# A change to a kernel

A Trainium2 kernel in Tile. Each change is traced through the code before it is run; then its result is given, and at the end why.

## The inputs

From the reference program:

~~~python
kernel_name = 'mk_flamingo_gated_d4_seqx_r4_3bc28d'
~~~

The reference program's inputs, by name, type and shape:

~~~text
x: float32 [16, 112, 256]
ctx_1024: float32 [16, 375, 256]
mask_Bx1xSxS2_ik1: int32 [16, 1, 112, 375]
mask_BxSxS2_ff0: float32 [16, 112, 375]
g_xattn: float32 [4]
g_ffn: float32 [4]
L0_xattn_wq: float32 [256, 256]
L0_xattn_wk: float32 [256, 256]
L0_xattn_wv: float32 [256, 256]
L0_xattn_wo: float32 [256, 256]
L0_xattn_bo: float32 [256]
L0_ffn_gate_w: float32 [8, 256]
L0_ffn_gate_b: float32 [8]
L0_ffn_expert_w: float32 [8, 256, 256]
L0_ffn_expert_b: float32 [8, 256]
L1_xattn_wq: float32 [256, 256]
L1_xattn_wk: float32 [256, 256]
L1_xattn_wv: float32 [256, 256]
L1_xattn_wo: float32 [256, 256]
L1_xattn_bq: float32 [256]
L1_xattn_bk: float32 [256]
L1_xattn_bv: float32 [256]
L1_xattn_bo: float32 [256]
L1_ffn_gate_w: float32 [8, 256]
L1_ffn_gate_b: float32 [8]
L1_ffn_expert_w: float32 [8, 256, 256]
L1_ffn_expert_b: float32 [8, 256]
L2_xattn_wq: float32 [256, 256]
L2_xattn_bq: float32 [256]
L2_xattn_wk: float32 [256, 256]
L2_xattn_bk: float32 [256]
L2_xattn_wv: float32 [256, 256]
L2_xattn_bv: float32 [256]
L2_xattn_wo: float32 [256, 256]
L2_xattn_bo: float32 [256]
L2_ffn_w1: float32 [8, 256, 1024]
L2_ffn_b1: float32 [8, 1024]
L2_ffn_w2: float32 [8, 1024, 256]
L2_ffn_b2: float32 [8, 256]
L3_xattn_Wq: float32 [256, 256]
L3_xattn_Wk: float32 [256, 256]
L3_xattn_Wv: float32 [256, 256]
L3_ffn_w_gate: float32 [704, 256]
L3_ffn_w_up: float32 [704, 256]
L3_ffn_w_down: float32 [256, 704]
~~~

## The kernel

This version passes the check below. Parts that the changes do not touch are left out, as marked.

~~~python
from contextlib import ExitStack
import numpy as np
import concourse.bass as bass
import concourse.tile as tile
from concourse import mybir
from concourse._compat import with_exitstack
from concourse.masks import make_identity
# ... lines 8 to 13 stand in the diff
PSUM = bass.MemoryType.PSUM
B, S, D, T = 16, 112, 256, 375
H, HD = 16, 16
E = 8
FF = 1024
FI = 704
P = 128
G = 4
NG = B // G
GS = G * S
TC = 125
NT = T // TC
IC = 88
NIC = FI // IC
QB = 16
EPS = 1e-5
BIG = 1.0e30
SIGN = 0x80000000
@with_exitstack
def tile_gated_xattn_stack(ctx: ExitStack, tc: tile.TileContext, a: dict, out: bass.AP):
    nc = tc.nc
    const = ctx.enter_context(tc.tile_pool(name="const", bufs=1))
    wpool = ctx.enter_context(tc.tile_pool(name="weights", bufs=2))
    big = ctx.enter_context(tc.tile_pool(name="big", bufs=2))
    act = ctx.enter_context(tc.tile_pool(name="act", bufs=2))
# ... lines 39 to 46 stand in the diff
        return psB.tile([P, 512], F32, tag="bank", name=name)
    x = []
    for g in range(NG):
        xg = const.tile([S, G, D], F32, tag=f"x{g}", name=f"x{g}")
        nc.sync.dma_start(xg, a["x"][g * G : (g + 1) * G].rearrange("b s d -> s b d"))
        x.append(xg)
    ident = const.tile([P, P], F32, tag="ident", name="ident")
    make_identity(nc, ident)
    half = const.tile([P, 1], F32, tag="half", name="half")
    nc.gpsimd.memset(half, -0.5)
    halves = half.to_broadcast([P, G])
    hmask = const.tile([P, 2], F32, tag="hmask", name="hmask")
    nc.scalar.dma_start(hmask, a["head_mask"])
    rank = const.tile([S, E], F32, tag="rank", name="rank")
    for e in range(E):
        nc.gpsimd.memset(rank[:, e : e + 1], float(E - e))
    ranks = rank[:, None, :].to_broadcast([S, G, E])
    graw = const.tile([P, 8], F32, tag="graw", name="graw")
    nc.scalar.dma_start(graw[:, 0:4], a["g_xattn"].partition_broadcast(P))
    nc.scalar.dma_start(graw[:, 4:8], a["g_ffn"].partition_broadcast(P))
    gate = const.tile([P, 8], F32, tag="gate", name="gate")
# ... lines 68 to 76 stand in the diff
        return t
    def load_row(name, tag, n):
        t = wpool.tile([P, n], F32, tag=tag, name=f"r_{name}")
        nc.scalar.dma_start(t, a[name].partition_broadcast(P))
        return t
    def attn_weights(layer):
        L = f"L{layer}_xattn_"
        w = {}
        for n in ("wq", "wk", "wv", "wo")[: 3 if layer == 3 else 4]:
            w[n] = load(wpool, L + n, [P, 2, D], n)
        for n in ("bq", "bk"):
            if L + n in a:
                w[n] = load(wpool, L + n, [P, 2], n, nc.scalar)
        for n in ("bv", "bo"):
            if L + n in a:
                w[n] = load_row(L + n, n, D)
        return w
    w_next = attn_weights(0)
    ctxT = []
    for g in range(NG):
        cg = ctxp.tile([P, 2, G * T], F32, tag=f"ctx{g}", name=f"ctx{g}")
        nc.sync.dma_start(cg, a["ctx"][:, :, g * G * T : (g + 1) * G * T])
        ctxT.append(cg)
    def layernorm(g, nm):
        st = small.tile([S, G, 6], F32, tag="st", name=f"st_{nm}")
        mv = small.tile([S, G, 2], F32, tag="mv", name=f"mv_{nm}")
        for j in range(G):
            nc.vector.bn_stats(st[:, j, :], x[g][:, j, :])
            nc.vector.bn_aggr(mv[:, j, :], st[:, j, :])
        neg = small.tile([S, G], F32, tag="neg", name=f"neg_{nm}")
        nc.gpsimd.tensor_scalar(neg, mv[:, :, 0], -1.0, None, ALU.mult)
        var = small.tile([S, G], F32, tag="var", name=f"var_{nm}")
        nc.gpsimd.tensor_scalar(var, mv[:, :, 1], EPS, None, ALU.add)
        rstd = small.tile([S, G], F32, tag="rstd", name=f"rstd_{nm}")
        nc.gpsimd.tensor_tensor(rstd, var, halves[:S], ALU.pow)
        xn = act.tile([S, G, D], F32, tag="xn", name=f"xn_{nm}")
        for j in range(G):
            nc.gpsimd.tensor_scalar(
                xn[:, j, :], x[g][:, j, :], neg[:, j : j + 1], rstd[:, j : j + 1], ALU.add, ALU.mult
            )
        return xn
    def transposed(xn, nm):
        xT = act.tile([P, 2, GS], F32, tag="xT", name=f"xT_{nm}")
        for k in range(2):
            pt = bank(f"pt_{nm}_{k}")
            for j in range(G):
                nc.tensor.transpose(pt[:, j * S : (j + 1) * S], xn[:, j, k * P : (k + 1) * P], ident[:S, :S])
            if k == 0:
                nc.scalar.copy(xT[:, k, :], pt[:, :GS])
            else:
                nc.vector.tensor_copy(xT[:, k, :], pt[:, :GS])
        return xT
    def gated_row(row, col, nm):
        r = small.tile([S, D], F32, tag="grow", name=f"grow_{nm}", bufs=2)
        nc.gpsimd.tensor_scalar(r, row[:S], gate[:S, col : col + 1], None, ALU.mult)
        return r
    def project(ps, w, c, rhs, n):
        for k in range(2):
            nc.tensor.matmul(
# ... lines 136 to 142 stand in the diff
            if "bk" in w:
                nc.scalar.activation(kT[:, c, :], pk[:, :T], AF.Identity, bias=w["bk"][:, c : c + 1])
            else:
                nc.scalar.copy(kT[:, c, :], pk[:, :T])
        return kT
    def values(w, rhs, t, nm):
        pv = bank(f"pv_{nm}_{t}")
        for k in range(2):
            nc.tensor.matmul(
# ... lines 152 to 267 stand in the diff
            m = small.tile([S, G], F32, tag="tm", name=f"tm_{nm}_{i}")
            nc.vector.tensor_reduce(m, v, AX.X, ALU.max)
            eq = small.tile([S, G, E], F32, tag="teq", name=f"teq_{nm}_{i}")
            nc.vector.tensor_tensor(eq, v, m[:, :, None].to_broadcast([S, G, E]), ALU.is_equal)
            nc.vector.tensor_tensor(eq, eq, ranks, ALU.mult)
            f = small.tile([S, G], F32, tag="tf", name=f"tf_{nm}_{i}")
            nc.vector.tensor_reduce(f, eq, AX.X, ALU.max)
            oh = small.tile([S, G, E], F32, tag="toh", name=f"toh_{nm}_{i}")
            nc.vector.tensor_tensor(oh, ranks, f[:, :, None].to_broadcast([S, G, E]), ALU.is_equal)
            picked.append(oh)
            if i == 0:
                v2 = small.tile([S, G, E], F32, tag="tv", name=f"tv_{nm}")
                nc.vector.scalar_tensor_tensor(v2, oh, -BIG, v, ALU.mult, ALU.add)
                v = v2
        keep = small.tile([S, G, E], F32, tag="keep", name=f"keep_{nm}")
        nc.vector.tensor_tensor(keep, picked[0], picked[1], ALU.add)
        return keep
    def over_experts(t):
        return t[:, :, None].to_broadcast([S, G, E])
    def moe(layer):
        L = f"L{layer}_ffn_"
# ... lines 289 to 293 left out
        for g in range(NG):
            nm = f"m{layer}_{g}"
            xT = transposed(layernorm(g, nm), nm)
# ... lines 297 to 321 left out
            sm = small.tile([S, G], F32, tag="gs", name=f"gs_{nm}")
# ... lines 323 to 334 left out
            for j in range(G):
                xb = x[g][:, j, :]
                for q in range(2):
                    pe = wide(f"pe_{nm}_{j}_{q}")
                    for n in range(2):
                        c0 = (2 * q + n) * 512
                        for k in range(2):
                            nc.tensor.matmul(
                                pe[:S, n, :],
                                xT[:, k, j * S : (j + 1) * S],
# ... lines 345 to 348 left out
                    for i in range(4):
                        e = 4 * q + i
                        o0 = (i % 2) * D
                        nc.vector.scalar_tensor_tensor(
                            xb, pe[:S, i // 2, o0 : o0 + D], gt[:, j, e : e + 1], xb, ALU.mult, ALU.add
                        )
                pb = bank(f"pb_{nm}_{j}")
                nc.tensor.matmul(pb[:S, :D], gT[:, j * S : (j + 1) * S], eb, start=True, stop=True)
                nc.vector.tensor_tensor(xb, pb[:S, :D], xb, ALU.add)
    def expert_choice_ffn(pool):
        b1 = load(wpool, "L2_ffn_b1", [P, E, FF // P], "b1", nc.scalar)
        gcol = gate[:S, 6:7]
        NF = FF // P
        for g in range(NG):
            nm = f"f2_{g}"
            xT = transposed(layernorm(g, nm), nm)
            for q in range(2):
                e = 2 * g + q
                w12 = big.tile([P, 2, 2 * FF], F32, tag="big", name=f"w12_{e}")
                w1 = w12[:, 0, :].rearrange("p (k f) -> p k f", k=2)
                w2 = w12[:, 1, :].rearrange("p (c d) -> p c d", c=NF)
                nc.sync.dma_start(w1, a["L2_ffn_w1"][e])
                nc.sync.dma_start(w2, a["L2_ffn_w2"][e])
# ... lines 372 to 378 stand in the diff
                        nc.tensor.matmul(
                            ph[:, : 2 * S],
                            w1[:, k, f * P : (f + 1) * P],
                            xT[:, k, q * 2 * S : (q + 1) * 2 * S],
                            start=(k == 0),
                            stop=(k == 1),
                        )
                    nc.scalar.activation(hT[:, f, :], ph[:, : 2 * S], AF.Gelu_apprx_tanh, bias=b1[:, e, f : f + 1])
                for i in range(2):
                    xb = x[g][:, 2 * q + i, :]
                    nc.gpsimd.tensor_tensor(xb, xb, brow, ALU.add)
                    py = bank(f"py_{nm}_{e}_{i}")
                    for f in range(NF):
                        nc.tensor.matmul(
                            py[:S, :D],
                            hT[:, f, i * S : (i + 1) * S],
                            w2[:, f, :],
                            start=(f == 0),
                            stop=(f == NF - 1),
                        )
                    nc.vector.scalar_tensor_tensor(xb, py[:S, :D], gcol, xb, ALU.mult, ALU.add)
    def one_head_attention(pool, w):
        gcol = gate[:S, 3:4]
# ... lines 402 to 408 stand in the diff
                nc.vector.tensor_copy(qT[:, c, 0, :], pq[:, :GS])
            for j in range(G):
                b = g * G + j
                nb = f"3_{b}"
                rhs = ctxT[g][:, :, j * T : (j + 1) * T]
                mask = pool.tile([S, T], F32, tag="upper", name=f"mask_{nb}")
                nc.sync.dma_start(mask, a["mask_BxSxS2_ff0"][b])
                kT = keys(pool, w, rhs, nb)
                v = pool.tile([TC, NT, D], F32, tag="sm", name=f"v_{nb}")
                for t in range(NT):
                    pv = values(w, rhs, t, nb)
                    nc.vector.tensor_copy(v[:, t, :], pv[:TC, :D])
                ps = bank(f"ps_{nb}")
                for c in range(2):
                    nc.tensor.matmul(
                        ps[:S, :T], qT[:, c, 0, j * S : (j + 1) * S], kT[:, c, :], start=(c == 0), stop=(c == 1)
                    )
                sm = pool.tile([S, 2, T], F32, tag="ex", name=f"sm_{nb}", bufs=3)
                nc.vector.scalar_tensor_tensor(sm[:, 0, :], ps[:S, :T], D**-0.5, mask, ALU.mult, ALU.add)
                nmax = small.tile([S, 2], F32, tag="nmax", name=f"nmax_{nb}")
                nc.vector.tensor_reduce(nmax[:, 0:1], sm[:, 0, :], AX.X, ALU.max, negate=True)
                ex = pool.tile([S, 2, T], F32, tag="ex", name=f"ex_{nb}", bufs=3)
                rs = small.tile([S, H], F32, tag="rs", name=f"rs_{nb}")
                nc.scalar.activation(ex[:, 0, :], sm[:, 0, :], AF.Exp, bias=nmax[:, 0:1], accum_out=rs[:, 0:1])
                pt = bank(f"pe_{nb}")
                for t in range(NT):
                    nc.tensor.transpose(pt[:TC, t * S : (t + 1) * S], ex[:, 0, t * TC : (t + 1) * TC], ident[:S, :S])
                exT = pool.tile([TC, NT, S], F32, tag="exT", name=f"exT_{nb}", bufs=4)
                nc.scalar.copy(exT, pt[:TC, : NT * S].rearrange("t (c s) -> t c s", s=S))
                po = bank(f"po_{nb}")
                for t in range(NT):
                    nc.tensor.matmul(po[:S, :D], exT[:, t, :], v[:, t, :], start=(t == 0), stop=(t == NT - 1))
                ri = small.tile([S, H], F32, tag="ri", name=f"ri_{nb}")
                nc.vector.reciprocal(ri[:, 0:1], rs[:, 0:1])
                nc.vector.tensor_scalar(ri[:, 0:1], ri[:, 0:1], gcol, None, ALU.mult)
                xb = x[g][:, j, :]
                nc.vector.scalar_tensor_tensor(xb, po[:S, :D], ri[:, 0:1], xb, ALU.mult, ALU.add)
    def fp4(pool, src, rows, n, nm):
# ... lines 447 to 454 left out
        nc.vector.tensor_reduce(amax, blocks(src), AX.X, ALU.max, apply_absolute_value=True)
        scale = pool.tile([P, 64], F32, tag="scale", name=f"scale_{nm}")[:rows, :nb]
        nc.vector.tensor_scalar(scale, amax, 1.0 / 6.0, 1e-12, ALU.mult, ALU.max)
        inv = pool.tile([P, 64], F32, tag="inv", name=f"inv_{nm}")[:rows, :nb]
# ... lines 459 to 477 left out
    def fp4_ffn(pool, raw_gu, raw_d):
        gcol = gate[:S, 7:8]
        wT = []
        for m in range(2):
            t = pool.tile([P, 2, FI], F32, tag=f"wT{m}", name=f"wT{m}", bufs=1)
            for hh in range(2):
                src = raw_gu[:, m, hh * 4 * D : (hh + 1) * 4 * D]
                q = fp4(pool, src, IC, 4 * D, f"w{m}_{hh}")
                for k in range(2):
                    pt = bank(f"pw_{m}_{hh}_{k}")
# ... lines 488 to 494 left out
        for k in range(2):
            q = fp4(pool, raw_d[:, k, :], P, FI, f"wd_{k}")
            for hh in range(2):
                pt = bank(f"pwd_{k}_{hh}")
# ... lines 499 to 505 left out
        for g in range(NG):
            nm = f"f3_{g}"
            xn = layernorm(g, nm)
            xq = fp4(pool, xn.rearrange("s g d -> s (g d)"), S, G * D, nm)
            xT = transposed(xq.rearrange("s (g d) -> s g d", d=D), nm)
            for j in range(G):
                pgu = []
                for m in range(2):
                    ps = wide(f"pgu_{nm}_{j}_{m}")
# ... lines 515 to 523 left out
                    pgu.append(ps[:S, :, : FI // 2])
                h = pool.tile([S, 2, FI // 2], F32, tag="h", name=f"h_{nm}_{j}")
                nc.scalar.activation(h, pgu[0], AF.Silu)
                nc.vector.tensor_tensor(h, pgu[1], h, ALU.mult)
                hq = fp4(pool, h.rearrange("s n f -> s (n f)"), S, FI, f"h{nm}_{j}")
                hT = pool.tile([IC, NIC, S], F32, tag="hqT", name=f"hqT_{nm}_{j}")
                for hh in range(2):
                    pt = bank(f"pht_{nm}_{j}_{hh}")
                    for i in range(4):
                        c = hh * 4 + i
                        nc.tensor.transpose(pt[:IC, i * S : (i + 1) * S], hq[:, c * IC : (c + 1) * IC], ident[:S, :S])
                    nc.scalar.copy(
                        hT[:, hh * 4 : (hh + 1) * 4, :], pt[:IC, : 4 * S].rearrange("p (c s) -> p c s", s=S)
                    )
                py = bank(f"py_{nm}_{j}")
                for c in range(NIC):
                    nc.tensor.matmul(py[:S, :D], hT[:, c, :], wd[:, c, :], start=(c == 0), stop=(c == NIC - 1))
                xb = x[g][:, j, :]
                nc.vector.scalar_tensor_tensor(xb, py[:S, :D], gcol, xb, ALU.mult, ALU.add)
                nc.sync.dma_start(out[g * G + j], xb)
    with early:
        pool = early.enter_context(tc.tile_pool(name="attn", bufs=2))
        for layer in range(3):
            w, w_next = w_next, attn_weights(layer + 1)
            attention(pool, layer, w)
            if layer < 2:
# ... lines 550 to 555 stand in the diff
    with tc.tile_pool(name="ffn", bufs=2) as pool:
        fp4_ffn(pool, raw_gu, raw_d)
def _rows(w):
    k, n = w.shape
    return w.reshape(k // P, P, n).transpose(1, 0, 2)
def _layout(v):
    a = {"x": v["x"]}
    a["ctx"] = _rows(v["ctx_1024"].transpose(2, 0, 1).reshape(D, B * T))
    for n in ("mask_Bx1xSxS2_ik1", "mask_BxSxS2_ff0", "g_xattn", "g_ffn"):
        a[n] = v[n]
    for layer in range(4):
        L = f"L{layer}_xattn_"
        for n in ("wq", "wk", "wv", "wo"):
            if layer == 3:
                if n == "wo":
                    continue
                a[L + n] = _rows(v[L + n.capitalize()].T)
            else:
                a[L + n] = _rows(v[L + n] if layer == 2 else v[L + n].T)
        for n in ("bq", "bk"):
            if L + n in v:
                a[L + n] = v[L + n].reshape(2, P).T
        for n in ("bv", "bo"):
            if L + n in v:
                a[L + n] = v[L + n]
    for layer in range(2):
        L = f"L{layer}_ffn_"
# ... lines 583 to 612 left out
~~~

## The check

Each version is built for the chip and then run in the instruction-level simulator with its race detector on. The run must end, and the outputs must be finite and agree with the reference within bounds. A version can fail by a data race, a semaphore race, a deadlock, NaN or inf, wrong values, a read of memory that it has not written, or a refusal by the build. The simulator fills memory that was never written with NaN and refuses most reads of bytes that still belong to an earlier tile. Tile gives a tile its slot at its first write; tiles of one tag take their slots in the order in which the code first writes them, while other ready work may be reordered; a deadlock over slots is found when the kernel is built.

## Change 1, to the kernel above

~~~diff
--- before.py
+++ after.py
@@ -8,6 +8,8 @@
 F32 = mybir.dt.float32
 I32 = mybir.dt.int32
 U32 = mybir.dt.uint32
+BF16 = mybir.dt.bfloat16
+PE = mybir.EngineType.PE
 AF = mybir.ActivationFunctionType
 ALU = mybir.AluOpType
 AX = mybir.AxisListType
@@ -39,8 +41,9 @@
     small = ctx.enter_context(tc.tile_pool(name="small", bufs=4))
     early = ExitStack()
     ctxp = early.enter_context(tc.tile_pool(name="ctx", bufs=1))
-    psA = ctx.enter_context(tc.tile_pool(name="psA", bufs=2, space=PSUM))
-    psB = ctx.enter_context(tc.tile_pool(name="psB", bufs=4, space=PSUM))
+    ps_ctx = ExitStack()
+    psA = ps_ctx.enter_context(tc.tile_pool(name="psA", bufs=3, space=PSUM))
+    psB = ps_ctx.enter_context(tc.tile_pool(name="psB", bufs=2, space=PSUM))
     def wide(name):
         return psA.tile([P, 2, 512], F32, tag="wide", name=name)
     def bank(name):
@@ -68,9 +71,21 @@
     nc.scalar.activation(gate, graw, AF.Tanh)
     vpads = []
     for i in range(2):
-        vp = ctxp.tile([TC, NT, H // 2, 4, HD], F32, tag=f"vpad{i}", name=f"vpad{i}")
-        nc.gpsimd.memset(vp, 0.0)
-        vpads.append(vp)
+        vpads.append(ctxp.tile([TC, NT, H // 2, 4, HD], F32, tag=f"vpad{i}", name=f"vpad{i}"))
+    def fill_vpads(value):
+        for vp in vpads:
+            nc.gpsimd.memset(vp[:, :, :, 1:3, :], value)
+    identb = const.tile([P, P], BF16, tag="identb", name="identb")
+    nc.gpsimd.tensor_copy(identb, ident)
+    onesb = const.tile([P, TC], BF16, tag="onesb", name="onesb")
+    nc.gpsimd.memset(onesb, 1.0)
+    mparts = []
+    for i in range(2):
+        mp = const.tile([S, 4, 4, 32], BF16, tag=f"mparts{i}", name=f"mparts{i}")
+        nc.gpsimd.memset(mp, 0.0)
+        mparts.append(mp)
+    hsel = const.tile([P, 2], F32, tag="hsel", name="hsel")
+    nc.gpsimd.tensor_scalar(hsel, hmask, float(HD) ** 0.5, None, ALU.mult)
     def load(pool, name, shape, tag, eng=None, dtype=F32):
         t = pool.tile(shape, dtype, tag=tag, name=f"w_{name}")
         (eng or nc.sync).dma_start(t, a[name])
@@ -136,7 +151,7 @@
                 ps[:, :n], w[:, k, c * P : (c + 1) * P], rhs[:, k, :], start=(k == 0), stop=(k == 1)
             )
     def keys(pool, w, rhs, nm):
-        kT = pool.tile([P, 2, T], F32, tag="kT", name=f"kT_{nm}")
+        kT = pool.tile([P, 2, T], F32, tag="kT", name=f"kT_{nm}", bufs=3)
         for c in range(2):
             pk = bank(f"pk_{nm}_{c}")
             project(pk, w["wk"], c, rhs, T)
@@ -152,116 +167,346 @@
                 pv[:TC, :D], rhs[:, k, t * TC : (t + 1) * TC], w["wv"][:, k, :], start=(k == 0), stop=(k == 1)
             )
         return pv
+    CTS = [(c, t) for c in range(2) for t in range(NT)]
     def attention(pool, layer, w):
-        col = layer
-        for g in range(NG):
-            nm = f"{layer}_{g}"
-            xT = transposed(layernorm(g, f"a{nm}"), f"a{nm}")
-            brow = gated_row(w["bo"], col, f"a{nm}")
-            qm = pool.tile([P, 2, 2, GS], F32, tag="qm", name=f"qm_{nm}", bufs=1)
+        L = str(layer)
+        xTs, qms, kTs, vps, nms, mrs, exs, pos, oTs = {}, {}, {}, {}, {}, {}, {}, {}, {}
+        rss, uppers = {}, {}
+        masked = layer == 1
+        fill_vpads(0.0 if masked else 1.0)
+        browof = {}
+        def queries_T(g, k):
+            nm = f"a{L}_{g}"
+            if k == 0:
+                browof[g] = gated_row(w["bo"], layer, nm)
+                xTs[g] = (layernorm(g, nm), act.tile([P, 2, GS], F32, tag="xT", name=f"xT_{nm}"))
+            xn, xT = xTs[g]
+            pt = bank(f"pt_{nm}_{k}")
+            for j in range(G):
+                nc.tensor.transpose(pt[:, j * S : (j + 1) * S], xn[:, j, k * P : (k + 1) * P], ident[:S, :S])
+            nc.scalar.copy(xT[:, k, :], pt[:, :GS])
+        def queries(g, c):
+            xT = xTs[g][1]
+            if c == 0:
+                qms[g] = pool.tile([P, 2, 2, GS], F32, tag="qm", name=f"qm_{L}_{g}", bufs=2)
+            qm = qms[g]
+            pq = bank(f"pq_{L}_{g}_{c}")
+            project(pq, w["wq"], c, xT, GS)
+            for p in range(2):
+                if "bq" in w:
+                    nc.vector.tensor_scalar(
+                        qm[:, c, p, :], pq[:, :GS], w["bq"][:, c : c + 1], hmask[:, p : p + 1], ALU.add, ALU.mult
+                    )
+                else:
+                    nc.vector.tensor_scalar(qm[:, c, p, :], pq[:, :GS], hmask[:, p : p + 1], None, ALU.mult)
+            if c == 1:
+                for j in range(G):
+                    nc.gpsimd.tensor_tensor(x[g][:, j, :], x[g][:, j, :], browof[g], ALU.add)
+        def rhs_of(b):
+            g, j = divmod(b, G)
+            return ctxT[g][:, :, j * T : (j + 1) * T]
+        def keys_of(b, c):
+            if b >= B:
+                return
+            if c == 0:
+                kTs[b] = pool.tile([P, 2, T], F32, tag="kT", name=f"kT_{L}_{b}", bufs=3)
+            pk = bank(f"pk_{L}_{b}_{c}")
+            project(pk, w["wk"], c, rhs_of(b), T)
+            if "bk" in w:
+                nc.scalar.activation(kTs[b][:, c, :], pk[:, :T], AF.Identity, bias=w["bk"][:, c : c + 1])
+            else:
+                nc.scalar.copy(kTs[b][:, c, :], pk[:, :T])
+        def values_of(b, ts):
+            if b >= B:
+                return
+            vp = vps[b] = vpads[b % 2]
+            pv = bank(f"pv_{L}_{b}_{ts[0]}")
+            for i, t in enumerate(ts):
+                for k in range(2):
+                    nc.tensor.matmul(
+                        pv[:TC, i * D : (i + 1) * D],
+                        rhs_of(b)[:, k, t * TC : (t + 1) * TC],
+                        w["wv"][:, k, :],
+                        start=(k == 0),
+                        stop=(k == 1),
+                    )
+            for i, t in enumerate(ts):
+                dst = vp[:, t, :, 0:4:3, :]
+                src = pv[:TC, i * D : (i + 1) * D].rearrange("t (r p d) -> t r p d", p=2, d=HD)
+                if "bv" in w:
+                    row = w["bv"][:TC].rearrange("t (r p d) -> t r p d", p=2, d=HD)
+                    nc.vector.tensor_tensor(dst, src, row, ALU.add)
+                else:
+                    nc.vector.tensor_copy(dst, src)
+        def scores(b, cp):
+            if b >= B:
+                return None
+            c, p = divmod(cp, 2)
+            g, j = divmod(b, G)
+            halves_ = []
+            for h in range(2):
+                ps = wide(f"ps_{L}_{b}_{cp}_{h}")
+                for i in range(2):
+                    r = 2 * h + i
+                    rows = slice(32 * r, 32 * r + 32)
+                    nc.tensor.matmul(
+                        ps[:S, i, :T],
+                        qms[g][rows, c, p, j * S : (j + 1) * S],
+                        kTs[b][rows, c, :],
+                        start=True,
+                        stop=True,
+                    )
+                halves_.append(ps)
+            return halves_
+        def maxima(b, cp):
+            if b >= B:
+                return
+            if cp == 0:
+                nms[b] = small.tile([S, 4, 4], F32, tag="nm", name=f"nm_{L}_{b}")
+            for h, ps in enumerate(scores(b, cp)):
+                nc.vector.tensor_reduce(nms[b][:, cp, 2 * h : 2 * h + 2], ps[:S, :, :T], AX.X, ALU.max, negate=True)
+        def max_rows(b):
+            if b >= B:
+                return
+            mp, nm = mparts[b % 2], nms[b]
+            rest = nm
+            for i in range(3):
+                nc.gpsimd.tensor_copy(mp[:, :, :, i], rest)
+                if i < 2:
+                    left = small.tile([S, 4, 4], F32, tag="left", name=f"left_{L}_{b}_{i}")
+                    nc.gpsimd.tensor_tensor(left, rest, mp[:, :, :, i], ALU.subtract)
+                    rest = left
+            pt = psB.tile([P, 1024], BF16, tag="bank", name=f"pm_{L}_{b}")
+            for cp in range(4):
+                nc.tensor.transpose(
+                    pt[:, cp * S : (cp + 1) * S], mp[:, cp, :, :].rearrange("s r i -> s (r i)"), identb[:S, :S]
+                )
+            mr = mrs[b] = pool.tile([P, 4, S], BF16, tag="mr", name=f"mr_{L}_{b}")
+            nc.vector.tensor_copy(mr, pt[:, : 4 * S].rearrange("p (c s) -> p c s", s=S))
+        def exponentials(b, i):
+            g, j = divmod(b, G)
+            e = exs[b, i] = pool.tile([TC, 4, 2, 2, S], F32, tag="ex", name=f"ex_{L}_{b}_{i}", bufs=3)
+            pairs = [wide(f"pt_{L}_{b}_{i}_{h}") for h in range(2)]
+            for q in range(2):
+                c, t = CTS[2 * i + q]
+                for r in range(4):
+                    rows = slice(32 * r, 32 * r + 32)
+                    nc.tensor.matmul(
+                        pairs[r // 2][:TC, r % 2, q * 2 * S : (q + 1) * 2 * S],
+                        kTs[b][rows, c, t * TC : (t + 1) * TC],
+                        qms[g][rows, c, :, j * S : (j + 1) * S],
+                        start=True,
+                        stop=False,
+                        skip_group_check=True,
+                    )
+                for r in range(4):
+                    rows = slice(32 * r, 32 * r + 3)
+                    nc.tensor.matmul(
+                        pairs[r // 2][:TC, r % 2, q * 2 * S : (q + 1) * 2 * S],
+                        onesb[rows, :],
+                        mrs[b][rows, 2 * c : 2 * c + 2, :],
+                        start=False,
+                        stop=True,
+                        skip_group_check=True,
+                    )
+            for h in range(2):
+                nc.scalar.activation(
+                    e[:, 2 * h : 2 * h + 2].rearrange("t r q p s -> t r (q p s)"), pairs[h][:TC, :, : 4 * S], AF.Exp
+                )
+        def weighted(b, i):
+            if b < 0:
+                return
+            if i == 0:
+                pos[b] = bank(f"po_{L}_{b}")
+            po, e, vp = pos[b], exs.pop((b, i)), vps[b]
+            for q in range(2):
+                c, t = CTS[2 * i + q]
+                for p in range(2):
+                    for r in range(4):
+                        nc.tensor.matmul(
+                            po[32 * r : 32 * r + 32, (2 * c + p) * S : (2 * c + p + 1) * S],
+                            vp[:, t, 4 * c + r, 2 * p : 2 * p + 2, :],
+                            e[:, r, q, p, :],
+                            start=(i == 0 and q == 0 and p == 0),
+                            stop=(t == NT - 1),
+                            skip_group_check=True,
+                        )
+        def normalised(b):
+            if b < 0:
+                return
+            po = pos.pop(b)[:, : 4 * S].rearrange("q (c p s) -> q c p s", p=2, s=S)
+            sums = pool.tile([P, 2, S], F32, tag="sums", name=f"sums_{L}_{b}")
+            nc.vector.tensor_scalar(sums, po[:, :, 0, :], hsel[:, 1:2], None, ALU.mult)
+            nc.vector.scalar_tensor_tensor(sums, po[:, :, 1, :], hsel[:, 0:1], sums, ALU.mult, ALU.add)
+            vals = pool.tile([P, 2, S], F32, tag="vals", name=f"vals_{L}_{b}")
+            nc.scalar.mul(vals, po[:, :, 0, :], hsel[:, 0:1])
+            nc.vector.scalar_tensor_tensor(vals, po[:, :, 1, :], hsel[:, 1:2], vals, ALU.mult, ALU.add)
+            nc.vector.reciprocal(sums, sums)
+            inv = pool.tile([P, 2, S], F32, tag="inv", name=f"inv_{L}_{b}")
+            nc.vector.stream_shuffle(inv, sums, [(q + HD) % 32 for q in range(32)])
+            oTs[b] = pool.tile([P, 2, S], F32, tag="oT", name=f"oT_{L}_{b}")
+            nc.vector.tensor_tensor(oTs[b], vals, inv, ALU.mult)
+        def output(b):
+            if b < 0:
+                return
+            g, j = divmod(b, G)
+            oT = oTs.pop(b)
+            py = bank(f"py_{L}_{b}")
             for c in range(2):
-                pq = bank(f"pq_{nm}_{c}")
-                project(pq, w["wq"], c, xT, GS)
-                for p in range(2):
-                    if "bq" in w:
-                        nc.vector.tensor_scalar(
-                            qm[:, c, p, :], pq[:, :GS], w["bq"][:, c : c + 1], hmask[:, p : p + 1], ALU.add, ALU.mult
+                nc.tensor.matmul(py[:S, :D], oT[:, c, :], w["wo"][:, c, :], start=(c == 0), stop=(c == 1))
+            xb = x[g][:, j, :]
+            nc.vector.scalar_tensor_tensor(xb, py[:S, :D], gate[:S, layer : layer + 1], xb, ALU.mult, ALU.add)
+        def mask_of(b):
+            if b >= B:
+                return
+            mk = pool.tile([S, T], I32, tag="mk", name=f"mk_{L}_{b}")
+            nc.sync.dma_start(mk, a["mask_Bx1xSxS2_ik1"][b, 0])
+            uppers[b] = pool.tile([S, T], F32, tag="upper", name=f"up_{L}_{b}")
+            nc.gpsimd.tensor_scalar(uppers[b], mk, 0, -BIG, ALU.is_equal, ALU.mult)
+            nc.gpsimd.tensor_scalar(uppers[b], uppers[b], 100.0, None, ALU.add)
+            rss[b] = small.tile([S, H], F32, tag="rs", name=f"rs_{L}_{b}")
+        def masked_weights(b, cp):
+            if b >= B:
+                return
+            c, p = divmod(cp, 2)
+            if cp == 0:
+                mask_of(b)
+            sm = exs[b, cp] = pool.tile([S, 4, T], F32, tag="ex", name=f"sm_{L}_{b}_{cp}", bufs=3)
+            for h, ps in enumerate(scores(b, cp)):
+                part = sm[:, 2 * h : 2 * h + 2, :]
+                nc.vector.scalar_tensor_tensor(
+                    part, ps[:S, :, :T], -100.0, uppers[b][:, None, :].to_broadcast([S, 2, T]), ALU.max, ALU.min
+                )
+                nmax = small.tile([S, 2], F32, tag="nmax", name=f"nmax_{L}_{b}_{cp}_{h}")
+                nc.vector.tensor_reduce(nmax, part, AX.X, ALU.max, negate=True)
+                nc.gpsimd.tensor_scalar(nmax, nmax, 100.0, None, ALU.min)
+                for i in range(2):
+                    head = 8 * c + 2 * (2 * h + i) + p
+                    nc.scalar.activation(
+                        part[:, i, :], part[:, i, :], AF.Exp, bias=nmax[:, i : i + 1], accum_out=rss[b][:, head : head + 1]
+                    )
+        def turned(b, cp):
+            sm = exs.pop((b, cp))
+            eT = exs[b, cp, "T"] = pool.tile([TC, 4, NT, S], F32, tag="eT", name=f"eT_{L}_{b}_{cp}")
+            for h in range(2):
+                pt = wide(f"pe_{L}_{b}_{cp}_{h}")
+                for i in range(2):
+                    for t in range(NT):
+                        nc.tensor.transpose(
+                            pt[:TC, i, t * S : (t + 1) * S], sm[:, 2 * h + i, t * TC : (t + 1) * TC], ident[:S, :S]
                         )
-                    else:
-                        nc.vector.tensor_scalar(qm[:, c, p, :], pq[:, :GS], hmask[:, p : p + 1], None, ALU.mult)
-            for j in range(G):
-                nc.gpsimd.tensor_tensor(x[g][:, j, :], x[g][:, j, :], brow, ALU.add)
-                attend(pool, layer, w, g, j, qm)
-    def attend(pool, layer, w, g, j, qm):
-        b = g * G + j
-        nm = f"{layer}_{b}"
-        rhs = ctxT[g][:, :, j * T : (j + 1) * T]
-        kT = keys(pool, w, rhs, nm)
-        vpad = vpads[b % 2]
-        for t in range(NT):
-            pv = values(w, rhs, t, nm)
-            pv4 = pv[:TC, :D].rearrange("t (r p d) -> t r p d", p=2, d=HD)
-            for p in range(2):
-                if "bv" in w:
-                    nc.vector.tensor_tensor(
-                        vpad[:, t, :, 3 * p, :],
-                        pv4[:, :, p, :],
-                        w["bv"][:TC].rearrange("t (r p d) -> t r p d", p=2, d=HD)[:, :, p, :],
-                        ALU.add,
-                    )
-                else:
-                    nc.vector.tensor_copy(vpad[:, t, :, 3 * p, :], pv4[:, :, p, :])
-        upper = None
-        if layer == 1:
-            mk = pool.tile([S, T], I32, tag="mk", name=f"mk_{nm}")
-            nc.sync.dma_start(mk, a["mask_Bx1xSxS2_ik1"][b, 0])
-            upper = pool.tile([S, T], F32, tag="upper", name=f"up_{nm}")
-            nc.vector.tensor_scalar(upper, mk, 0, -BIG, ALU.is_equal, ALU.mult)
-            nc.gpsimd.tensor_scalar(upper, upper, 100.0, None, ALU.add)
-        rs = small.tile([S, H], F32, tag="rs", name=f"rs_{nm}")
-        po = bank(f"po_{nm}")
-        for r8 in range(H // 2):
-            c, r = divmod(r8, 4)
-            rows = slice(32 * r, 32 * r + 32)
-            ps = wide(f"ps_{nm}_{r8}")
-            for p in range(2):
-                nc.tensor.matmul(
-                    ps[:S, p, :T], qm[rows, c, p, j * S : (j + 1) * S], kT[rows, c, :], start=True, stop=True
+                nc.scalar.copy(
+                    eT[:, 2 * h : 2 * h + 2].rearrange("t r c s -> t r (c s)"), pt[:TC, :, : NT * S]
                 )
-            sc = ps[:S, :, :T]
-            nmax = small.tile([S, 2], F32, tag="nmax", name=f"nmax_{nm}_{r8}")
-            if layer == 1:
-                sm = pool.tile([S, 2, T], F32, tag="sm", name=f"sm_{nm}_{r8}")
-                for p in range(2):
-                    nc.vector.scalar_tensor_tensor(sm[:, p, :], ps[:S, p, :T], -100.0, upper, ALU.max, ALU.min)
-                sc = sm
-                nc.vector.tensor_reduce(nmax, sc, AX.X, ALU.max, negate=True)
-                nc.vector.tensor_scalar(nmax, nmax, 100.0, None, ALU.min)
-            else:
-                nc.vector.tensor_reduce(nmax, sc, AX.X, ALU.max, negate=True)
-            ex = pool.tile([S, 2, T], F32, tag="ex", name=f"ex_{nm}_{r8}", bufs=3)
-            for p in range(2):
-                h = 2 * r8 + p
-                nc.scalar.activation(
-                    ex[:, p, :], sc[:, p, :], AF.Exp, bias=nmax[:, p : p + 1], accum_out=rs[:, h : h + 1]
-                )
-            for p in range(2):
-                pt = bank(f"pe_{nm}_{r8}_{p}")
-                for t in range(NT):
-                    nc.tensor.transpose(pt[:TC, t * S : (t + 1) * S], ex[:, p, t * TC : (t + 1) * TC], ident[:S, :S])
-                exT = pool.tile([TC, NT, S], F32, tag="exT", name=f"exT_{nm}_{r8}_{p}", bufs=4)
-                src = pt[:TC, : NT * S].rearrange("t (c s) -> t c s", s=S)
-                if p == 0:
-                    nc.vector.tensor_copy(exT, src)
-                else:
-                    nc.scalar.copy(exT, src)
-                for t in range(NT):
+        def weighted_masked(b, cp):
+            if b < 0:
+                return
+            c, p = divmod(cp, 2)
+            if cp == 0:
+                pos[b] = bank(f"po_{L}_{b}")
+            po, eT, vp = pos[b], exs.pop((b, cp, "T")), vps[b]
+            for t in range(NT):
+                for r in range(4):
                     nc.tensor.matmul(
-                        po[rows, c * S : (c + 1) * S],
-                        vpad[:, t, r8, 2 * p : 2 * p + 2, :],
-                        exT[:, t, :],
+                        po[32 * r : 32 * r + 32, c * S : (c + 1) * S],
+                        vp[:, t, 4 * c + r, 2 * p : 2 * p + 2, :],
+                        eT[:, r, t, :],
                         start=(p == 0 and t == 0),
                         stop=(p == 1 and t == NT - 1),
                     )
-        ri = small.tile([S, H], F32, tag="ri", name=f"ri_{nm}")
-        nc.vector.reciprocal(ri, rs)
-        rx = pool.tile([S, H, HD], F32, tag="rx", name=f"rx_{nm}")
-        nc.gpsimd.tensor_copy(rx, ri[:, :, None].to_broadcast([S, H, HD]))
-        rxf = rx.rearrange("s h d -> s (h d)")
-        pr = bank(f"pr_{nm}")
-        for c in range(2):
-            nc.tensor.transpose(pr[:, c * S : (c + 1) * S], rxf[:, c * P : (c + 1) * P], ident[:S, :S])
-        rT = pool.tile([P, 2 * S], F32, tag="rT", name=f"rT_{nm}")
-        nc.scalar.copy(rT, pr[:, : 2 * S])
-        oT = pool.tile([P, 2 * S], F32, tag="oT", name=f"oT_{nm}")
-        nc.vector.tensor_tensor(oT, po[:, : 2 * S], rT, ALU.mult)
-        py = bank(f"py_{nm}")
-        for c in range(2):
-            nc.tensor.matmul(
-                py[:S, :D], oT[:, c * S : (c + 1) * S], w["wo"][:, c, :], start=(c == 0), stop=(c == 1)
-            )
-        xb = x[g][:, j, :]
-        nc.vector.scalar_tensor_tensor(xb, py[:S, :D], gate[:S, layer : layer + 1], xb, ALU.mult, ALU.add)
+        def normalised_masked(b):
+            if b < 0:
+                return
+            po = pos.pop(b)
+            ri = small.tile([S, H], F32, tag="ri", name=f"ri_{L}_{b}")
+            nc.vector.reciprocal(ri, rss.pop(b))
+            rx = pool.tile([S, H, HD], F32, tag="rx", name=f"rx_{L}_{b}")
+            nc.gpsimd.tensor_copy(rx, ri[:, :, None].to_broadcast([S, H, HD]))
+            rxf = rx.rearrange("s h d -> s (h d)")
+            pr = bank(f"pr_{L}_{b}")
+            for c in range(2):
+                nc.tensor.transpose(pr[:, c * S : (c + 1) * S], rxf[:, c * P : (c + 1) * P], ident[:S, :S])
+            rT = pool.tile([P, 2 * S], F32, tag="inv", name=f"rT_{L}_{b}")
+            nc.scalar.copy(rT, pr[:, : 2 * S])
+            oTs[b] = pool.tile([P, 2, S], F32, tag="oT", name=f"oT_{L}_{b}")
+            nc.vector.tensor_tensor(oTs[b].rearrange("q c s -> q (c s)"), po[:, : 2 * S], rT, ALU.mult)
+        def queries_ahead(b, slot):
+            g = b // G + 1
+            if g < NG:
+                piece = {(0, 0): (queries_T, 0), (1, 0): (queries_T, 1), (2, 0): (queries, 0), (2, 1): (queries, 1)}
+                found = piece.get((b % G, slot))
+                if found:
+                    found[0](g, found[1])
+        with tc.manual_schedule(engines={PE}):
+            for k in range(2):
+                queries_T(0, k)
+            for c in range(2):
+                queries(0, c)
+            if masked:
+                keys_of(0, 0)
+                keys_of(0, 1)
+                masked_weights(0, 0)
+                values_of(0, (0, 1))
+                values_of(0, (2,))
+                keys_of(1, 0)
+                keys_of(1, 1)
+                units = [(b, cp) for b in range(B) for cp in range(4)]
+                for u, (b, cp) in enumerate(units):
+                    if u + 1 < len(units):
+                        masked_weights(*units[u + 1])
+                    if u:
+                        weighted_masked(*units[u - 1])
+                    if cp == 0:
+                        values_of(b + 1, (0, 1))
+                        queries_ahead(b, 0)
+                    elif cp == 1:
+                        normalised_masked(b - 1)
+                        values_of(b + 1, (2,))
+                        keys_of(b + 2, 0)
+                    elif cp == 2:
+                        output(b - 1)
+                        queries_ahead(b, 1)
+                    else:
+                        keys_of(b + 2, 1)
+                    turned(b, cp)
+                weighted_masked(*units[-1])
+                normalised_masked(B - 1)
+                output(B - 1)
+            else:
+                keys_of(0, 0)
+                keys_of(0, 1)
+                maxima(0, 0)
+                values_of(0, (0, 1))
+                maxima(0, 1)
+                values_of(0, (2,))
+                maxima(0, 2)
+                keys_of(1, 0)
+                maxima(0, 3)
+                keys_of(1, 1)
+                max_rows(0)
+                for b in range(B):
+                    values_of(b + 1, (0, 1))
+                    exponentials(b, 0)
+                    weighted(b - 1, 2)
+                    normalised(b - 1)
+                    maxima(b + 1, 0)
+                    values_of(b + 1, (2,))
+                    maxima(b + 1, 1)
+                    keys_of(b + 2, 0)
+                    exponentials(b, 1)
+                    weighted(b, 0)
+                    output(b - 1)
+                    maxima(b + 1, 2)
+                    queries_ahead(b, 0)
+                    maxima(b + 1, 3)
+                    keys_of(b + 2, 1)
+                    queries_ahead(b, 1)
+                    exponentials(b, 2)
+                    weighted(b, 1)
+                    max_rows(b + 1)
+                weighted(B - 1, 2)
+                normalised(B - 1)
+                output(B - 1)
     def top2(v, nm):
         picked = []
         for i in range(2):
@@ -372,7 +617,7 @@
                 b2 = wpool.tile([P, D], F32, tag="b2", name=f"b2_{e}")
                 nc.scalar.dma_start(b2, a["L2_ffn_b2"][e].partition_broadcast(P))
                 brow = gated_row(b2, 6, f"f2_{e}")
-                hT = pool.tile([P, NF, 2 * S], F32, tag="qm", name=f"hT_{e}", bufs=1)
+                hT = pool.tile([P, NF, 2 * S], F32, tag="qm", name=f"hT_{e}", bufs=2)
                 for f in range(NF):
                     ph = bank(f"ph_{e}_{f}")
                     for k in range(2):
@@ -402,7 +647,7 @@
         for g in range(NG):
             nm = f"3_{g}"
             xT = transposed(layernorm(g, f"a{nm}"), f"a{nm}")
-            qT = pool.tile([P, 2, 2, GS], F32, tag="qm", name=f"qT_{nm}", bufs=1)
+            qT = pool.tile([P, 2, 2, GS], F32, tag="qm", name=f"qT_{nm}", bufs=2)
             for c in range(2):
                 pq = bank(f"pq_{nm}_{c}")
                 project(pq, w["wq"], c, xT, GS)
@@ -550,6 +795,9 @@
                 moe(layer)
             else:
                 expert_choice_ffn(pool)
+        ps_ctx.close()
+        psA = ctx.enter_context(tc.tile_pool(name="psA2", bufs=2, space=PSUM))
+        psB = ctx.enter_context(tc.tile_pool(name="psB2", bufs=4, space=PSUM))
         raw_gu = load(big, "L3_ffn_w_gate_up", [IC, 2, NIC * D], "big")
         raw_d = load(big, "L3_ffn_w_down", [P, 2, FI], "big")
         one_head_attention(pool, w_next)
~~~

### Trace

1. Hunks in order.
 - New names `BF16` and `PE`.
 - PSUM pools become `psA` bufs=3 and `psB` bufs=2, held in `ps_ctx`.
 - `vpad0/1` lose the full memset; only `vp[:, :, :, 1:3, :]` is filled, once per layer. New const tiles: `identb`, `onesb`, `mparts0/1`, `hsel`.
 - `kT` takes bufs=3.
 - `attention` is rewritten as pieces under `manual_schedule(engines={PE})`: tags `qm` bufs=2, `ex` enlarged, new tags `eT`, `mr`, `sums`, `vals`, `inv`; tag `rT` disappears.
 - `hT` and `qT` take `qm` with bufs=2.
 - PSUM pools are swapped before layer 3.

2. PSUM capacity. A `wide` tile is [P, 2, 512] F32, 4096 bytes or two banks: 3 × 2 + 2 × 1 = 8 banks. After `ps_ctx.close()`, 2 × 2 + 4 = 8. `wide` and `bank` look up `psA`/`psB` in the enclosing function, so the rebinding reaches them. It fits.

3. Bank slots. Can `po`, held from `weighted(b, 0)` to `normalised(b)` in the next trip, starve `bank`? It takes one of two slots; `py`, `pk`, `pt` and `pv` pass one after another through the other, each evacuated by ACT or DVE. The last reads of `po(b-1)` are in `normalised(b - 1)`, depending only on earlier PE work. Slots come from a free pool, so no cycle appears.

4. Accumulation in `po`. For each quadrant 32r, `start` is true only at i=0, q=0, p=0. The Trainium skill's PSUM page says that `first_mm` clears bits over the bank and the quadrants written, and that later matmuls overwrite where the bit is clear. Columns (2c+p)·112 are disjoint and end at 448. Correct.

5. Accumulation in `exponentials`. Bank (r//2, r%2) belongs to one r, so one row tile per bank. The q=0 pair (scores, then `onesb`) completes before the q=1 `start=True` clears bits, and the data stays. Columns 0:224 and 224:448 fit. `mp` positions 0..2 transpose to rows 32r..32r+2, which match `slice(32 * r, 32 * r + 3)`; the matmul adds the three-part negative maximum.

6. `normalised`. For p=0 rows 0-15 hold values and rows 16-31 sums, because slots 0:2 are v and ones; p=1 is reversed. The shuffle by 16 puts the right reciprocal beside each value. Whatever scale `hmask` has cancels between `vals` and `sums`. Each DVE instruction has at most one PSUM tensor input.

7. Order of `vpads`. Trip b=1 runs `values_of(b + 1, (0, 1))`, which writes `vpads[2 % 2]` at t=0 and t=1. Then `weighted(b - 1, 2)` reads `vps[0]`, also `vpads[0]`, at `CTS[4:6]` = (1,1), (1,2). So t=1 already holds batch 2. Does a later line undo this? The dependency follows traced order, so the read gets the new values. A middle trip, b=8, gives batch 7 the t=1 values of batch 9. At b=15 `values_of(16)` returns, so batches 14 and 15 are right. This mixes another batch into heads 8..15 in layers 0 and 2: finite wrong data, if the kernel is built. The masked loop puts `weighted_masked(*units[u - 1])` before `values_of(b + 1, ...)`, so it is sound.

8. Slots of the SBUF rings. `ex`: (b-1,2) and (b,0) live together, two of three. `kT`: b, b+1, b+2 live together, three of three. `qm`: current and next group, two of two. No starvation.

9. SBUF space has grown a lot; does it fit? Bytes per partition while `early` is open:
 - `ctx`: four tiles 2 × 1500 × 4 = 12000, so 48000; two vpads 1536 × 4, so 12288. Sum 60288.
 - `x0..3`: 4 × 4096 = 16384.
 - `big`: `w12` is 16384, bufs 2, so 32768.
 - `weights`: wq, wk, wv, wo 2048 each × 2 = 16384; bv, bo 4096; b2 2048. Sum 22528.
 - `act`: (4096 + 3584) × 2 = 15360.
 Running total 147328.

10. The `attn` pool, by tag:
 - `qm` 7168 × 2 = 14336; `kT` 3000 × 3 = 9000.
 - `ex` 1792 × 4 × 3 = 21504; `eT` 5376 × 2 = 10752.
 - `exT` (layer 3) 1344 × 4 = 5376; `sm` (`v` of layer 3) 3072 × 2 = 6144.
 - `upper` 3000; `mk` 3000.
 - `sums`, `vals`, `inv`, `oT` 1792 each, 7168.
 - `rx` 2048; `mr` 1792.
 Sum 84120. The total is 231448 before `small` and the rest of `const` (`mparts` 2048, `ident` 512, `identb` and `onesb` about 512).

11. Limit. The Trainium skill's SBUF page gives 224 KiB active, 229376 bytes, and about 208 KiB usable after the descriptor scratch. The printed tags alone pass both; the usable size is exceeded by about 18,600 bytes. Is the passing kernel consistent with this count? Its `attn` sum is 7168 + 6000 + 9000 + 5376 + 3000 + 3000 + 6144 + 2048 + 1792 + 1792 = 45320, giving 192648 plus small tiles, under about 208 KiB. The count agrees with a kernel that builds.

12. Could pools overlap in time? `ctxp` and `attn` are both entered on `early`; `const`, `weights`, `big` and `act` are on `ctx`. All are open together, and only PSUM pools are closed early. Tags in one pool hold separate slots, so layer 3's `exT` and `sm` do not overlay `eT` or `ex`. The left-out lines can only add tiles.

13. Weighing. Two faults stand: SBUF overflow at build, and `vpads` overwritten one read too soon. The overflow comes first, since it stops the build before any value exists. The residual doubt is whether the allocator reserves every tag of an open pool at once; if it does not, wrong values follow. The forecast is that the build will refuse for lack of SBUF space.

Verdict before the run: the build refuses it (chance of passing: 4 in 100).

### Result

The version was refused by the build.

~~~text
ValueError: Not enough space for pool "attn" with 82.1875 kb per partition, max_allocated=0 in MemoryType.SB. There was 46.96875 kb per partition left
  Pool allocated at kernel.py:790
  line 858, in kernel: tile_gated_xattn_stack(tc, aps, out)
~~~

## Trying a fix

Steps 9 to 13 found it: step 10's 84120 bytes, padded, are the message's 82.1875 kb for "attn", against 46.96875 kb left. Layer-exclusive tiles must share slots. Step 7's `vpads` order and a masked `po` slot cycle that step 3 missed are mended too.

~~~diff
--- before.py
+++ after.py
@@ -282,9 +282,9 @@
                     pt[:, cp * S : (cp + 1) * S], mp[:, cp, :, :].rearrange("s r i -> s (r i)"), identb[:S, :S]
                 )
-            mr = mrs[b] = pool.tile([P, 4, S], BF16, tag="mr", name=f"mr_{L}_{b}")
+            mr = mrs[b] = pool.tile([P, 4, S], BF16, tag="rx", name=f"mr_{L}_{b}")
             nc.vector.tensor_copy(mr, pt[:, : 4 * S].rearrange("p (c s) -> p c s", s=S))
         def exponentials(b, i):
             g, j = divmod(b, G)
-            e = exs[b, i] = pool.tile([TC, 4, 2, 2, S], F32, tag="ex", name=f"ex_{L}_{b}_{i}", bufs=3)
+            e = exs[b, i] = big.tile([TC, 4, 2, 2, S], F32, tag="big", name=f"ex_{L}_{b}_{i}")
             pairs = [wide(f"pt_{L}_{b}_{i}_{h}") for h in range(2)]
             for q in range(2):
@@ -336,8 +336,8 @@
                 return
             po = pos.pop(b)[:, : 4 * S].rearrange("q (c p s) -> q c p s", p=2, s=S)
-            sums = pool.tile([P, 2, S], F32, tag="sums", name=f"sums_{L}_{b}")
+            sums = pool.tile([P, 2, S], F32, tag="mk", name=f"sums_{L}_{b}")
             nc.vector.tensor_scalar(sums, po[:, :, 0, :], hsel[:, 1:2], None, ALU.mult)
             nc.vector.scalar_tensor_tensor(sums, po[:, :, 1, :], hsel[:, 0:1], sums, ALU.mult, ALU.add)
-            vals = pool.tile([P, 2, S], F32, tag="vals", name=f"vals_{L}_{b}")
+            vals = pool.tile([P, 2, S], F32, tag="upper", name=f"vals_{L}_{b}")
             nc.scalar.mul(vals, po[:, :, 0, :], hsel[:, 0:1])
             nc.vector.scalar_tensor_tensor(vals, po[:, :, 1, :], hsel[:, 1:2], vals, ALU.mult, ALU.add)
@@ -372,5 +372,5 @@
             if cp == 0:
                 mask_of(b)
-            sm = exs[b, cp] = pool.tile([S, 4, T], F32, tag="ex", name=f"sm_{L}_{b}_{cp}", bufs=3)
+            sm = exs[b, cp] = big.tile([S, 4, T], F32, tag="big", name=f"sm_{L}_{b}_{cp}")
             for h, ps in enumerate(scores(b, cp)):
                 part = sm[:, 2 * h : 2 * h + 2, :]
@@ -458,8 +458,8 @@
                         weighted_masked(*units[u - 1])
                     if cp == 0:
+                        normalised_masked(b - 1)
                         values_of(b + 1, (0, 1))
                         queries_ahead(b, 0)
                     elif cp == 1:
-                        normalised_masked(b - 1)
                         values_of(b + 1, (2,))
                         keys_of(b + 2, 0)
@@ -486,7 +486,7 @@
                 max_rows(0)
                 for b in range(B):
-                    values_of(b + 1, (0, 1))
                     exponentials(b, 0)
                     weighted(b - 1, 2)
+                    values_of(b + 1, (0, 1))
                     normalised(b - 1)
                     maxima(b + 1, 0)
@@ -660,5 +660,5 @@
                 nc.sync.dma_start(mask, a["mask_BxSxS2_ff0"][b])
                 kT = keys(pool, w, rhs, nb)
-                v = pool.tile([TC, NT, D], F32, tag="sm", name=f"v_{nb}")
+                v = pool.tile([TC, NT, D], F32, tag="eT", name=f"v_{nb}")
                 for t in range(NT):
                     pv = values(w, rhs, t, nb)
@@ -669,9 +669,9 @@
                         ps[:S, :T], qT[:, c, 0, j * S : (j + 1) * S], kT[:, c, :], start=(c == 0), stop=(c == 1)
                     )
-                sm = pool.tile([S, 2, T], F32, tag="ex", name=f"sm_{nb}", bufs=3)
+                sm = pool.tile([S, 1, T], F32, tag="mk", name=f"sm_{nb}")
                 nc.vector.scalar_tensor_tensor(sm[:, 0, :], ps[:S, :T], D**-0.5, mask, ALU.mult, ALU.add)
                 nmax = small.tile([S, 2], F32, tag="nmax", name=f"nmax_{nb}")
                 nc.vector.tensor_reduce(nmax[:, 0:1], sm[:, 0, :], AX.X, ALU.max, negate=True)
-                ex = pool.tile([S, 2, T], F32, tag="ex", name=f"ex_{nb}", bufs=3)
+                ex = pool.tile([S, 1, T], F32, tag="mk", name=f"ex_{nb}")
                 rs = small.tile([S, H], F32, tag="rs", name=f"rs_{nb}")
                 nc.scalar.activation(ex[:, 0, :], sm[:, 0, :], AF.Exp, bias=nmax[:, 0:1], accum_out=rs[:, 0:1])
@@ -679,5 +679,5 @@
                 for t in range(NT):
                     nc.tensor.transpose(pt[:TC, t * S : (t + 1) * S], ex[:, 0, t * TC : (t + 1) * TC], ident[:S, :S])
-                exT = pool.tile([TC, NT, S], F32, tag="exT", name=f"exT_{nb}", bufs=4)
+                exT = pool.tile([TC, NT, S], F32, tag="rx", name=f"exT_{nb}")
                 nc.scalar.copy(exT, pt[:TC, : NT * S].rearrange("t (c s) -> t c s", s=S))
                 po = bank(f"po_{nb}")
~~~

Padded, "attn" becomes 46400 bytes against 48096 left. Large exponentials borrow the two `big` slots between uses; each third tile follows its predecessor's reads. In the masked loop `po(b-1)`, `po(b)` and `pr` wanted three of two banks; normalising earlier needs two. `values_of` now follows `weighted(b - 1, 2)`. Shared tags add waits, and left-out `moe` lines likely leave `big` free during attention. Scheduling of the manual PE order and unseen API limits remain the risk. Chance of passing: 69 in 100.

The patched version passed the check.

The run confirms that the patched "attn" fits and that the check passes; the patched version was not run on a chip. The patch cures the space fault. The two reorderings were not tested alone, so neither is proven. It gives up the third `ex` slot, two of layer 3's four `exT` slots and the freedom of `big` during attention. "Layer-exclusive tiles must share slots" is too strong: fewer `bufs` also free bytes. The `moe` clause guesses at left-out lines.

## Why change 1 failed

The rule comes from the message: a pool must fit whole, every tag times its `bufs`, into what the pools already open leave. Tags that different layers use count together. Before the change the third `ex` slot and layer 3's own tags were affordable, because `ex` was 3000 bytes a slot, `qm` had one slot and `kT` two, and `eT`, `mr`, `sums` and `vals` did not exist.

The masked cycle, by the code, has its own rule: a PE order set by hand needs, at each first write by PE, a slot whose release does not rest on PE work that stands later in that order.

On a chip. The build refuses this version, so no program exists and nothing reaches a chip.

The trace in hindsight. Steps 9 to 11 decided it: 231448 printed bytes against about 208 KiB. The message settles step 13's doubt: the pool's whole size is demanded at once. Step 9 leaves out the printed `b1`, `bq` and `bk` of `weights`, which only add to the total; steps 10 and 12 left `small` and the unprinted tiles open.

Step 3 is false: "no cycle appears". In the masked loop at cp 1, `weighted_masked(*units[u - 1])` first writes `po(b)`, then `normalised_masked(b - 1)` needs a bank for `pr` while `po(b-1)` still waits for `rT`. Both `psB` slots are held, likely a build deadlock (not run). The patched version calls `normalised_masked(b - 1)` at cp 0.

So step 13's "Two faults stand" is false: three do. Step 7's overwritten `vpads` holds by the code (not run); the patched version puts `values_of(b + 1, (0, 1))` after `weighted(b - 1, 2)`.

To carry over. When a change enlarges or adds tags in a pool that is open beside others, add up every tag's padded bytes times bufs against what is left. Also count PSUM slots separately for each branch of a hand-ordered PE schedule.
